# Per-turn step order rearranged: hot-table products spread over both halves, and the second and third MLP layers moved one turn later

A Trainium2 kernel in raw Bass, reviewed for correctness before it was run.

## The reference

~~~python
import numpy as np
import jax
import jax.numpy as jnp
def _softmax(x, axis=-1):
    return jax.nn.softmax(x, axis=axis)
def _gelu(x):
    return jax.nn.gelu(x, approximate=True)
def _silu(x):
    return jax.nn.silu(x)
def _sigmoid(x):
    return jax.nn.sigmoid(x)
def _layernorm(x, axis=-1, eps=1e-05):
    m = jnp.mean(x, axis=axis, keepdims=True)
    v = jnp.var(x, axis=axis, keepdims=True)
    return (x - m) / jnp.sqrt(v + eps)
def _scatter_add(tgt, idx, src, axis=0):
    return tgt.at[idx].add(src)
def _segment_sum(src, seg, n):
    return jax.ops.segment_sum(src, seg, n)
kernel_name = 'mk_dlrm_tower_d1_rec_r8_507c0c'
def setup_inputs(seed: int=0):
    np.random.seed(seed)
    _w = jnp.asarray
    def _rec_inputs():
        import jax
        import jax.numpy as jnp
        _tk = jax.random.key(seed)
        ids = jnp.stack([jax.random.randint(jax.random.fold_in(_tk, 200 + f), (2048,), 0, v, jnp.int32) for f, v in enumerate([1000, 1250, 125000, 1250, 1000, 1250, 12500, 1250, 12500, 12500, 12500, 12500, 1000, 1250, 12500, 1250, 1250, 1000, 1000, 12500, 12500, 1000, 1250, 1250, 1250, 1000])], axis=1)
        tbl_0 = 0.05 * jax.random.normal(jax.random.fold_in(_tk, 500 + 0), (1000, 128), jnp.float32)
        tbl_1 = 0.05 * jax.random.normal(jax.random.fold_in(_tk, 500 + 1), (1250, 128), jnp.float32)
        tbl_2 = 0.05 * jax.random.normal(jax.random.fold_in(_tk, 500 + 2), (125000, 128), jnp.float32)
        tbl_3 = 0.05 * jax.random.normal(jax.random.fold_in(_tk, 500 + 3), (1250, 128), jnp.float32)
        tbl_4 = 0.05 * jax.random.normal(jax.random.fold_in(_tk, 500 + 4), (1000, 128), jnp.float32)
        tbl_5 = 0.05 * jax.random.normal(jax.random.fold_in(_tk, 500 + 5), (1250, 128), jnp.float32)
        tbl_6 = 0.05 * jax.random.normal(jax.random.fold_in(_tk, 500 + 6), (12500, 128), jnp.float32)
        tbl_7 = 0.05 * jax.random.normal(jax.random.fold_in(_tk, 500 + 7), (1250, 128), jnp.float32)
        tbl_8 = 0.05 * jax.random.normal(jax.random.fold_in(_tk, 500 + 8), (12500, 128), jnp.float32)
        tbl_9 = 0.05 * jax.random.normal(jax.random.fold_in(_tk, 500 + 9), (12500, 128), jnp.float32)
        tbl_10 = 0.05 * jax.random.normal(jax.random.fold_in(_tk, 500 + 10), (12500, 128), jnp.float32)
        tbl_11 = 0.05 * jax.random.normal(jax.random.fold_in(_tk, 500 + 11), (12500, 128), jnp.float32)
        tbl_12 = 0.05 * jax.random.normal(jax.random.fold_in(_tk, 500 + 12), (1000, 128), jnp.float32)
        tbl_13 = 0.05 * jax.random.normal(jax.random.fold_in(_tk, 500 + 13), (1250, 128), jnp.float32)
        tbl_14 = 0.05 * jax.random.normal(jax.random.fold_in(_tk, 500 + 14), (12500, 128), jnp.float32)
        tbl_15 = 0.05 * jax.random.normal(jax.random.fold_in(_tk, 500 + 15), (1250, 128), jnp.float32)
        tbl_16 = 0.05 * jax.random.normal(jax.random.fold_in(_tk, 500 + 16), (1250, 128), jnp.float32)
        tbl_17 = 0.05 * jax.random.normal(jax.random.fold_in(_tk, 500 + 17), (1000, 128), jnp.float32)
        tbl_18 = 0.05 * jax.random.normal(jax.random.fold_in(_tk, 500 + 18), (1000, 128), jnp.float32)
        tbl_19 = 0.05 * jax.random.normal(jax.random.fold_in(_tk, 500 + 19), (12500, 128), jnp.float32)
        tbl_20 = 0.05 * jax.random.normal(jax.random.fold_in(_tk, 500 + 20), (12500, 128), jnp.float32)
        tbl_21 = 0.05 * jax.random.normal(jax.random.fold_in(_tk, 500 + 21), (1000, 128), jnp.float32)
        tbl_22 = 0.05 * jax.random.normal(jax.random.fold_in(_tk, 500 + 22), (1250, 128), jnp.float32)
        tbl_23 = 0.05 * jax.random.normal(jax.random.fold_in(_tk, 500 + 23), (1250, 128), jnp.float32)
        tbl_24 = 0.05 * jax.random.normal(jax.random.fold_in(_tk, 500 + 24), (1250, 128), jnp.float32)
        tbl_25 = 0.05 * jax.random.normal(jax.random.fold_in(_tk, 500 + 25), (1000, 128), jnp.float32)
        _rk = jax.random.fold_in(_tk, 7)
        r_dense_x = -0.000514642 + 1.00011 * jax.random.normal(jax.random.fold_in(_rk, 101), (2048, 128), jnp.float32)
        W_top1 = 0.0456912 * jax.random.normal(jax.random.fold_in(_tk, 801), (479, 512), jnp.float32)
        W_top2 = 0.0441942 * jax.random.normal(jax.random.fold_in(_tk, 802), (512, 256), jnp.float32)
        W_top3 = 0.0625 * jax.random.normal(jax.random.fold_in(_tk, 803), (256, 1), jnp.float32)
        b_top1 = jnp.zeros((512,), jnp.float32)
        b_top2 = jnp.zeros((256,), jnp.float32)
        return (r_dense_x, ids, tbl_0, tbl_1, tbl_2, tbl_3, tbl_4, tbl_5, tbl_6, tbl_7, tbl_8, tbl_9, tbl_10, tbl_11, tbl_12, tbl_13, tbl_14, tbl_15, tbl_16, tbl_17, tbl_18, tbl_19, tbl_20, tbl_21, tbl_22, tbl_23, tbl_24, tbl_25, W_top1, b_top1, W_top2, b_top2, W_top3)
    r_dense_x, ids, tbl_0, tbl_1, tbl_2, tbl_3, tbl_4, tbl_5, tbl_6, tbl_7, tbl_8, tbl_9, tbl_10, tbl_11, tbl_12, tbl_13, tbl_14, tbl_15, tbl_16, tbl_17, tbl_18, tbl_19, tbl_20, tbl_21, tbl_22, tbl_23, tbl_24, tbl_25, W_top1, b_top1, W_top2, b_top2, W_top3 = _rec_inputs()
    def _L0_rec_setup():
        import jax, jax.numpy as jnp
        import numpy as np
        F = 26
        D = 128
        B = 2048
        _TRIU_I, _TRIU_J = np.triu_indices(F + 1, k=1)
        _TRIU_I = jnp.asarray(_TRIU_I)
        _TRIU_J = jnp.asarray(_TRIU_J)
        key = jax.random.key(seed)
        k1, k2 = jax.random.split(key)
        sparse_x = jax.random.normal(k1, (B, F, D), dtype=jnp.float32)
        dense_x = jax.random.normal(k2, (B, D), dtype=jnp.float32)
        return {'sparse_x': sparse_x, 'dense_x': dense_x}
    _L0_rec_all = _L0_rec_setup()
    _L0_rec_in = {k: v for k, v in _L0_rec_all.items() if k in ()}
    del _L0_rec_all
    return {'r_dense_x': r_dense_x, 'ids': ids, 'tbl_0': tbl_0, 'tbl_1': tbl_1, 'tbl_2': tbl_2, 'tbl_3': tbl_3, 'tbl_4': tbl_4, 'tbl_5': tbl_5, 'tbl_6': tbl_6, 'tbl_7': tbl_7, 'tbl_8': tbl_8, 'tbl_9': tbl_9, 'tbl_10': tbl_10, 'tbl_11': tbl_11, 'tbl_12': tbl_12, 'tbl_13': tbl_13, 'tbl_14': tbl_14, 'tbl_15': tbl_15, 'tbl_16': tbl_16, 'tbl_17': tbl_17, 'tbl_18': tbl_18, 'tbl_19': tbl_19, 'tbl_20': tbl_20, 'tbl_21': tbl_21, 'tbl_22': tbl_22, 'tbl_23': tbl_23, 'tbl_24': tbl_24, 'tbl_25': tbl_25, 'W_top1': W_top1, 'b_top1': b_top1, 'W_top2': W_top2, 'b_top2': b_top2, 'W_top3': W_top3}
def reference(r_dense_x, ids, tbl_0, tbl_1, tbl_2, tbl_3, tbl_4, tbl_5, tbl_6, tbl_7, tbl_8, tbl_9, tbl_10, tbl_11, tbl_12, tbl_13, tbl_14, tbl_15, tbl_16, tbl_17, tbl_18, tbl_19, tbl_20, tbl_21, tbl_22, tbl_23, tbl_24, tbl_25, W_top1, b_top1, W_top2, b_top2, W_top3):
    import jax
    import jax.numpy as jnp
    def _L0_rec_ref(sparse_x, dense_x):
        import jax, jax.numpy as jnp
        import numpy as np
        F = 26
        D = 128
        B = 2048
        _TRIU_I, _TRIU_J = np.triu_indices(F + 1, k=1)
        _TRIU_I = jnp.asarray(_TRIU_I)
        _TRIU_J = jnp.asarray(_TRIU_J)
        combined = jnp.concatenate([sparse_x, dense_x[:, None, :]], axis=1)
        interact = jnp.einsum('bfd,bgd->bfg', combined, combined)
        return interact[:, _TRIU_I, _TRIU_J]
    e = jnp.stack([tbl_0[ids[:, 0]], tbl_1[ids[:, 1]], tbl_2[ids[:, 2]], tbl_3[ids[:, 3]], tbl_4[ids[:, 4]], tbl_5[ids[:, 5]], tbl_6[ids[:, 6]], tbl_7[ids[:, 7]], tbl_8[ids[:, 8]], tbl_9[ids[:, 9]], tbl_10[ids[:, 10]], tbl_11[ids[:, 11]], tbl_12[ids[:, 12]], tbl_13[ids[:, 13]], tbl_14[ids[:, 14]], tbl_15[ids[:, 15]], tbl_16[ids[:, 16]], tbl_17[ids[:, 17]], tbl_18[ids[:, 18]], tbl_19[ids[:, 19]], tbl_20[ids[:, 20]], tbl_21[ids[:, 21]], tbl_22[ids[:, 22]], tbl_23[ids[:, 23]], tbl_24[ids[:, 24]], tbl_25[ids[:, 25]]], axis=1)
    z = _L0_rec_ref(e, r_dense_x)
    z = z.reshape(z.shape[0], -1)
    h = jnp.concatenate([z, r_dense_x], axis=1)
    h = jnp.maximum(h @ W_top1 + b_top1, 0.0)
    h = jnp.maximum(h @ W_top2 + b_top2, 0.0)
    y = h @ W_top3
    return y
_drawn_inputs = setup_inputs
def setup_inputs(seed=0):
    import zlib
    import numpy as np
    out = dict(_drawn_inputs(seed))
    spreads = {'b_top1': (0.0, 0.1), 'b_top2': (0.0, 0.1)}
    factors = {}
    for name, (base, spread) in spreads.items():
        noise = np.random.default_rng([zlib.crc32(name.encode()), seed]).standard_normal(out[name].shape)
        drawn = base * np.exp(spread * noise) if base else spread * noise
        out[name] = jnp.asarray(drawn.astype(out[name].dtype))
    for name, factor in factors.items():
        out[name] = (out[name] * factor).astype(out[name].dtype)
    return out
~~~

## The kernel before

This version passed the check below.

~~~python
from contextlib import ExitStack
import concourse.bass as bass
from concourse import mybir
F32 = mybir.dt.float32
F32R = mybir.dt.float32r
I32 = mybir.dt.int32
ALU = mybir.AluOpType
ACT = mybir.ActivationFunctionType
P = 128
ROWS = (1000, 1250, 125000, 1250, 1000, 1250, 12500, 1250, 12500, 12500, 12500, 12500, 1000,
        1250, 12500, 1250, 1250, 1000, 1000, 12500, 12500, 1000, 1250, 1250, 1250, 1000)
NF = len(ROWS)
NHOT = 7
HOT = sorted(range(NF), key=lambda f: (ROWS[f], f))[:NHOT]
COLD = [f for f in range(NF) if f not in HOT]
NCOLD = len(COLD)
ORDER = COLD + [NF] + HOT
HROWS = ROWS[HOT[0]]
assert all(ROWS[f] == HROWS for f in HOT)
NCH = -(-HROWS // P)
HP = HROWS // NCH
assert HP * NCH == HROWS
FS = NF + 2
PER_BANK = 4
NGROUP = -(-(NCOLD + 1) // PER_BANK)
NQ = 4
QUAD = P // NQ
NSLOT = 2
NHB = 3
NPAIR = NF * (NF + 1) // 2
PSTEP = -(-NPAIR // P)
NSTEP = PSTEP + 1
H1, H2 = 512, 256
NH1, NH2 = H1 // P, H2 // P
HALF_A = ("T0", "I0", "I1", "T1", "I2", "I3", "A", "O0", "T2", "O1", "O2", "T3", "O3", "O4", "T4", "O5", "O6")
HALF_B = ("T0", "L0", "L1", "T1", "L2", "L3", "M0", "T2", "M1", "Y", "I0", "I1", "T3", "I2", "I3", "A", "T4")
NPIECE = 4
def pair_groups():
    groups, last, p = [], NF, 0
    while last > 0:
        first = max(1, last - PSTEP + 1)
        groups.append((first, last, p))
        p += last
        last = first - 1
    assert p <= P
    return groups
GROUPS = pair_groups()
def fills_bank(step):
    return step[0] in "TO"
def build(nc, ids, ids_hot, tables, hot_tables, dense, dense_t, w1, b1, w2, b2, w3,
          ident, limit, hot_row, ids_scratch, out):
    batch = dense.shape[0]
    ntile = batch // P
    nblock = ntile // NSLOT
    BLK = NSLOT * P
    body = [(s, step) for s, half in enumerate((HALF_A, HALF_B)) for step in half]
    fills = [b for b in body if fills_bank(b[1])]
    assert len(fills) == 2 * NGROUP + NHOT and len(set(body)) == len(body)
    with ExitStack() as ctx:
        def sb(name, shape, dt=F32):
            return ctx.enter_context(nc.sbuf_tensor(name, shape, dt))
        def psum(name, shape):
            return ctx.enter_context(nc.psum_tensor(name, shape, F32))
        def sem(name):
            return ctx.enter_context(nc.semaphore(name))
        ids_raw = sb("ids_raw", [P, ntile, NCOLD], I32)
        ids_neg = sb("ids_neg", [P, ntile, NCOLD], I32)
        ids_ok = sb("ids_ok", [P, ntile, NCOLD], I32)
        lim = sb("lim", [P, NCOLD], I32)
        hot_raw = sb("hot_raw", [P, NHOT * batch // P], I32)
        hot_neg = sb("hot_neg", [P, NHOT * batch // P], I32)
        hot_ok = sb("hot_ok", [P, NHOT * batch // P], I32)
        hrow = sb("hrow", [HP, NCH], I32)
        hot_ids = sb("hot_ids", [HP, NHOT, BLK], I32)
        idx = [sb(f"idx{s}", [P, NCOLD], I32) for s in range(NSLOT)]
        emb = [sb(f"emb{s}", [P, NCOLD + 1, P]) for s in range(NSLOT)]
        embT = sb("embT", [P, BLK, FS])
        dots = sb("dots", [P, max(NF * BLK, NHOT * NCH * P)])
        dots_v = dots[0:NF, 0:NF * BLK].rearrange("p (b s) -> p b s", b=NF)
        raw_tab = dots[0:HP, 0:NHOT * NCH * P].rearrange("p (t c d) -> p t c d", t=NHOT, c=NCH)
        z = sb("z", [P, NSTEP, BLK])
        tab_hi = sb("tab_hi", [HP, NHOT, NCH, P], F32R)
        tab_lo = sb("tab_lo", [HP, NHOT, NCH, P], F32R)
        hot = [sb(f"hot{k}", [HP, NCH, BLK], F32R) for k in range(NHB)]
        w1_sb = sb("w1_sb", [P, NSTEP, H1])
        w2_sb = sb("w2_sb", [P, NH1, H2])
        w3_sb = sb("w3_sb", [P, NH2])
        b1_sb = sb("b1_sb", [P, NH1])
        b2_sb = sb("b2_sb", [P, NH2])
        ident_sb = sb("ident_sb", [P, P])
        h1 = sb("h1", [P, NH1, BLK])
        h2 = sb("h2", [P, NH2, BLK])
        y = sb("y", [P, ntile])
        tp = [psum(f"tp{k}", [P, 512]) for k in range(2)]
        zp = [psum(f"zp{s}", [P, QUAD, 32]) for s in range(NSLOT)]
        hp = [psum(f"hp{k}", [P, 512]) for k in range(2)]
        ids_in = sem("ids_in")
        hot_in = sem("hot_in")
        ident_in = sem("ident_in")
        w_in = sem("w_in")
        table_in = [sem(f"table_in{t}") for t in range(NHOT)]
        table_hi = sem("table_hi")
        table_lo = sem("table_lo")
        clamped = sem("clamped")
        scratch_out = sem("scratch_out")
        z_zero = sem("z_zero")
        hot_ids_in = sem("hot_ids_in")
        idx_ready = [sem(f"idx_ready{s}") for s in range(NSLOT)]
        gathered = [[sem(f"gathered{s}_{g}") for g in range(NGROUP)] for s in range(NSLOT)]
        dense_in = [sem(f"dense_in{s}") for s in range(NSLOT)]
        tile_read = [sem(f"tile_read{s}") for s in range(NSLOT)]
        bank_full = [sem(f"bank_full{k}") for k in range(2)]
        bank_free = [sem(f"bank_free{k}") for k in range(2)]
        hot_made = sem("hot_made")
        hot_done = sem("hot_done")
        interacted = [sem(f"interacted{s}") for s in range(NSLOT)]
        dots_v_out = [sem(f"dots_by_vector{s}") for s in range(NSLOT)]
        dots_s_out = [sem(f"dots_by_scalar{s}") for s in range(NSLOT)]
        z_in = [sem(f"z_in{s}") for s in range(NSLOT)]
        h1_full = sem("h1_full")
        h1_ready = sem("h1_ready")
        h2_full = sem("h2_full")
        h2_ready = sem("h2_ready")
        y_full = sem("y_full")
        y_ready = sem("y_ready")
        stored = sem("stored")
        def members(g):
            return range(PER_BANK * g, min(PER_BANK * (g + 1), NCOLD + 1))
        def cold_members(g):
            return sum(f < NCOLD for f in members(g))
        def on_bank_full(step):
            return step[0] == "T" and step != f"T{NGROUP - 1}"
        def fill_number(s, step):
            return fills.index((s, step))
        def bank_of(s, step):
            return fill_number(s, step) % 2
        def freed_before(s, step):
            n = fill_number(s, step)
            return sum(m % 2 == n % 2 for m in range(n))
        def freed_per_turn(k):
            return sum(m % 2 == k for m in range(len(fills)))
        def full_upto(s, step):
            n = fill_number(s, step)
            return sum(m % 2 == n % 2 and on_bank_full(fills[m][1]) for m in range(n + 1))
        def full_per_turn(k):
            return sum(m % 2 == k and on_bank_full(fills[m][1]) for m in range(len(fills)))
        Z_MOVES = (len(GROUPS) + 1, len(GROUPS))
        dense_v = dense.rearrange("(t p) d -> t p d", p=P)
        block = ctx.enter_context(nc.Block())
        @block.sync
        def _(sp):
            sp.dma_start(ids_raw[:], ids).then_inc(ids_in, 16)
            sp.dma_start(lim[:], limit).then_inc(ids_in, 16)
            sp.dma_start(hrow[:], hot_row).then_inc(hot_in, 16)
            def load_dense(s, i):
                sp.dma_start(emb[s][:, NCOLD, :], dense_v[i * NSLOT + s, :, :]).then_inc(dense_in[s], 16)
            def load_hot_ids(i):
                src = ids_scratch.rearrange("p n -> (p n)").rearrange("(t b) -> t b", t=NHOT)[
                    :, bass.ds(i * BLK, BLK)]
                sp.dma_start(hot_ids[:], src[None, :, :].broadcast_to([HP, NHOT, BLK])
                             ).then_inc(hot_ids_in, 16)
            def move_dots(s, j, first=False):
                if s == 0 and not first:
                    sp.wait_ge(h1_full, j * NH1)
                sp.wait_ge(dots_v_out[s], j + 1)
                sp.wait_ge(dots_s_out[s], j + 1)
                for lo, hi, p in GROUPS:
                    sp.dma_start(z[p:p + hi, 0:hi - lo + 1, P * s:P * (s + 1)],
                                 dots_v[0:hi, lo - 1:hi, P * s:P * (s + 1)]).then_inc(z_in[s], 16)
                if s == 0:
                    sp.dma_start(z[:, NSTEP - 1, :], dense_t[:, bass.ds(j * BLK, BLK)]).then_inc(z_in[s], 16)
            def turn(i, first=False, last=False):
                if not first:
                    move_dots(1, i - 1)
                if not last:
                    sp.wait_ge(hot_made, i * NHOT + NHOT)
                    load_hot_ids(i + 1)
                    sp.wait_ge(tile_read[0], i + 1)
                    load_dense(0, i + 1)
                move_dots(0, i, first)
                if not last:
                    sp.wait_ge(tile_read[1], i + 1)
                    load_dense(1, i + 1)
            for s in range(NSLOT):
                load_dense(s, 0)
            sp.wait_ge(clamped, 9)
            sp.dma_start(ids_scratch, hot_ok[:]).then_inc(scratch_out, 16)
            sp.wait_ge(scratch_out, 16)
            load_hot_ids(0)
            sp.wait_ge(z_zero, 1)
            turn(0, first=True)
            with nc.sync.Fori(1, nblock - 1) as i:
                turn(i)
            turn(nblock - 1, last=True)
            move_dots(1, nblock - 1)
            sp.wait_ge(y_ready, nblock)
            sp.dma_start(out, y[:]).then_inc(stored, 16)
            sp.wait_ge(stored, 16)
        @block.gpsimd
        def _(pool):
            with nc.gpsimd.Fori(1, nblock + 1) as turn:
                for s in range(NSLOT):
                    pool.wait_ge(ids_in, 32)
                    pool.wait_ge(idx_ready[s], turn)
                    for n in range(NCOLD):
                        nc.gpsimd.indirect_dma_start(
                            emb[s][:, n, :], None, tables[COLD[n]],
                            bass.IndirectOffsetOnAxis(idx[s][:, n:n + 1], 0),
                        ).then_inc(gathered[s][n // PER_BANK], 16)
        def dots_copy(copy, s, c):
            return copy(dots_v[:, :, P * s + QUAD * c:P * s + QUAD * (c + 1)],
                        zp[s][32 * c:32 * c + NF, :, 0:NF].rearrange("a u b -> a b u"))
        @block.scalar
        def _(act):
            act.dma_start(ident_sb[:], ident).then_inc(ident_in, 16)
            act.dma_start(hot_raw[:], ids_hot).then_inc(hot_in, 16)
            for t in range(NHOT):
                act.dma_start(raw_tab[:, t, :, :], hot_tables[t].rearrange("(p c) d -> p c d", c=NCH)
                              ).then_inc(table_in[t], 16)
            act.dma_start(w1_sb[:], w1).then_inc(w_in, 16)
            act.dma_start(w2_sb[:], w2).then_inc(w_in, 16)
            act.dma_start(w3_sb[:], w3).then_inc(w_in, 16)
            act.dma_start(b1_sb[:], b1).then_inc(w_in, 16)
            act.dma_start(b2_sb[:], b2).then_inc(w_in, 16)
            for t in range(NHOT):
                act.wait_ge(table_in[t], 16)
                nc.scalar.copy(tab_hi[:, t, :, :], raw_tab[:, t, :, :]).then_inc(table_hi, 1)
            def embT_cols(s, lo, hi):
                return embT[:, P * s:P * (s + 1), lo:hi].rearrange("d b f -> d f b")
            def empty_bank(s, step, i, first):
                k = bank_of(s, step)
                n = int(step[1:])
                if step[0] == "O":
                    act.wait_ge(hot_done, i * NHOT + (n + 1))
                elif on_bank_full(step):
                    act.wait_ge(bank_full[k], i * full_per_turn(k) + full_upto(s, step))
                else:
                    act.wait_ge(tile_read[s], i + 1)
                if step[0] == "T":
                    if n == 0 and not first:
                        act.wait_ge(interacted[s], i)
                    m = members(n)
                    src = tp[k][:, 0:P * len(m)].rearrange("d (f b) -> d f b", b=P)
                    nc.scalar.copy(embT_cols(s, m[0], m[-1] + 1), src).then_inc(bank_free[k], 1)
                else:
                    if n == 0 and not first:
                        act.wait_ge(interacted[1], i)
                    nc.scalar.copy(embT[:, :, NCOLD + 1 + n], tp[k][:, 0:BLK]).then_inc(bank_free[k], 1)
            def copy_dots(s, j):
                act.wait_ge(interacted[s], j + 1)
                dots_copy(nc.scalar.copy, s, 2)
                dots_copy(nc.scalar.copy, s, 3).then_inc(dots_s_out[s], 1)
            def first_layer(m, j):
                act.wait_ge(h1_full, j * NH1 + (m + 1))
                nc.scalar.activation(h1[:, m, :], hp[m % 2][:, 0:BLK], ACT.Relu,
                                     bias=b1_sb[:, m:m + 1]).then_inc(h1_ready, 1)
            def second_layer(n, j):
                act.wait_ge(h2_full, j * NH2 + (n + 1))
                nc.scalar.activation(h2[:, n, :], hp[n % 2][:, 0:BLK], ACT.Relu,
                                     bias=b2_sb[:, n:n + 1]).then_inc(h2_ready, 1)
            def output(j):
                act.wait_ge(y_full, j + 1)
                nc.scalar.copy(y[:, bass.ds(j * NSLOT, NSLOT)], hp[0][:, 0:NSLOT]).then_inc(y_ready, 1)
            def turn(i, first=False):
                for s, step in body:
                    if fills_bank(step):
                        empty_bank(s, step, i, first)
                    elif step == "A" and s == 0 and not first:
                        copy_dots(1, i - 1)
                    elif step == "A" and s == 1:
                        copy_dots(0, i)
                    elif step[0] == "L" and not first:
                        first_layer(int(step[1:]), i - 1)
                    elif step[0] == "M" and not first:
                        second_layer(int(step[1:]), i - 1)
                    elif step == "Y" and not first:
                        output(i - 1)
            act.wait_ge(table_lo, NHOT)
            turn(0, first=True)
            with nc.scalar.Fori(1, nblock) as i:
                turn(i)
            copy_dots(1, nblock - 1)
            for m in range(NH1):
                first_layer(m, nblock - 1)
            for n in range(NH2):
                second_layer(n, nblock - 1)
            output(nblock - 1)
        @block.vector
        def _(dve):
            dve.wait_ge(ids_in, 32)
            lim_b = lim[:, None, :].broadcast_to([P, ntile, NCOLD])
            nc.vector.tensor_scalar(ids_neg[:], ids_raw[:], 0, None, ALU.is_lt).then_inc(clamped, 1)
            dve.wait_ge(clamped, 1)
            nc.vector.tensor_tensor(ids_neg[:], ids_neg[:], lim_b, ALU.mult).then_inc(clamped, 1)
            dve.wait_ge(clamped, 2)
            nc.vector.tensor_tensor(ids_ok[:], ids_raw[:], ids_neg[:], ALU.add).then_inc(clamped, 1)
            nc.vector.tensor_scalar(lim[:], lim[:], 1, None, ALU.subtract).then_inc(clamped, 1)
            dve.wait_ge(clamped, 4)
            nc.vector.tensor_tensor(ids_ok[:], ids_ok[:], lim_b, ALU.min).then_inc(clamped, 1)
            dve.wait_ge(clamped, 5)
            nc.vector.tensor_scalar(ids_ok[:], ids_ok[:], 0, None, ALU.max).then_inc(clamped, 1)
            dve.wait_ge(clamped, 6)
            def stage_indices(s, i):
                nc.vector.tensor_copy(idx[s][:], ids_ok[:, bass.ds(i * NSLOT + s, 1), :]
                                      ).then_inc(idx_ready[s], 1)
            for s in range(NSLOT):
                stage_indices(s, 0)
            dve.wait_ge(hot_in, 32)
            nc.vector.tensor_scalar(hot_neg[:], hot_raw[:], 0, HROWS, ALU.is_lt, ALU.mult).then_inc(clamped, 1)
            dve.wait_ge(clamped, 7)
            nc.vector.tensor_tensor(hot_ok[:], hot_raw[:], hot_neg[:], ALU.add).then_inc(clamped, 1)
            dve.wait_ge(clamped, 8)
            nc.vector.tensor_scalar(hot_ok[:], hot_ok[:], HROWS - 1, 0, ALU.min, ALU.max).then_inc(clamped, 1)
            nc.vector.memset(z[:], 0.0).then_inc(z_zero, 1)
            for t in range(NHOT):
                dve.wait_ge(table_hi, t + 1)
                nc.vector.tensor_tensor(tab_lo[:, t, :, :], raw_tab[:, t, :, :],
                                        tab_hi[:, t, :, :].bitcast(F32), ALU.subtract).then_inc(table_lo, 1)
            def make_hot(t, i, first):
                if t == 0:
                    dve.wait_ge(hot_ids_in, i * 16 + 16)
                if not first or t >= NHB:
                    dve.wait_ge(hot_done, i * NHOT + (t - NHB + 1))
                nc.vector.tensor_tensor(hot[(t % NHB)][:],
                                        hot_ids[:, t, :][:, None, :].broadcast_to([HP, NCH, BLK]),
                                        hrow[:, :, None].broadcast_to([HP, NCH, BLK]),
                                        ALU.is_equal).then_inc(hot_made, 1)
            def copy_dots(s, j):
                dve.wait_ge(interacted[s], j + 1)
                dots_copy(nc.vector.tensor_copy, s, 0)
                dots_copy(nc.vector.tensor_copy, s, 1).then_inc(dots_v_out[s], 1)
            def turn(i, first=False, last=False):
                for t in range(NHB):
                    make_hot(t, i, first)
                if not first:
                    copy_dots(1, i - 1)
                for t in range(NHB, NHOT):
                    make_hot(t, i, first)
                if not last:
                    dve.wait_ge(tile_read[0], i + 1)
                    stage_indices(0, i + 1)
                copy_dots(0, i)
                if not last:
                    dve.wait_ge(tile_read[1], i + 1)
                    stage_indices(1, i + 1)
            dve.wait_ge(table_lo, NHOT)
            turn(0, first=True)
            with nc.vector.Fori(1, nblock - 1) as i:
                turn(i)
            turn(nblock - 1, last=True)
            copy_dots(1, nblock - 1)
        @block.tensor
        def _(pe):
            def transpose_group(s, step, i, first):
                k, g = bank_of(s, step), int(step[1:])
                m = members(g)
                if cold := 16 * cold_members(g):
                    pe.wait_ge(gathered[s][g], i * cold + cold)
                if m[-1] == NCOLD:
                    pe.wait_ge(dense_in[s], i * 16 + 16)
                if not first or freed_before(s, step):
                    pe.wait_ge(bank_free[k], i * freed_per_turn(k) + freed_before(s, step))
                for f in m:
                    n = f - m[0]
                    last = nc.tensor.transpose(tp[k][:, P * n:P * (n + 1)], emb[s][:, f, :], ident_sb[:])
                last.then_inc(bank_full[k] if on_bank_full(step) else tile_read[s], 1)
            def hot_product(step, i, first):
                k, t = bank_of(0, step), int(step[1:])
                pe.wait_ge(hot_made, i * NHOT + (t + 1))
                if first:
                    pe.wait_ge(table_lo, t + 1)
                if not first or freed_before(0, step):
                    pe.wait_ge(bank_free[k], i * freed_per_turn(k) + freed_before(0, step))
                for c in range(NCH):
                    nc.tensor.matmul(tp[k][:, 0:BLK], tab_hi[:, t, c, :], hot[t % NHB][:, c, :],
                                     start=(c == 0), stop=False)
                    last = nc.tensor.matmul(tp[k][:, 0:BLK], tab_lo[:, t, c, :], hot[t % NHB][:, c, :],
                                            start=False, stop=(c == NCH - 1))
                last.then_inc(hot_done, 1)
            def interact(s, piece, j, first=False):
                if piece == 0:
                    for k in range(2):
                        upto = max(n for n in range(len(fills)) if n % 2 == k and fills[n][0] == s)
                        done = sum(n % 2 == k for n in range(upto + 1))
                        pe.wait_ge(bank_free[k], j * freed_per_turn(k) + done)
                    if not first:
                        pe.wait_ge(dots_v_out[s], j)
                        pe.wait_ge(dots_s_out[s], j)
                n = QUAD // NPIECE
                for u in range(n * piece, n * (piece + 1)):
                    for c in range(NQ):
                        b = P * s + QUAD * c + u
                        last = nc.tensor.matmul(zp[s][32 * c:32 * c + NF, u, 0:NF],
                                                embT[:, b, 0:NF], embT[:, b, 1:NF + 1],
                                                start=True, stop=True)
                if piece == NPIECE - 1:
                    last.then_inc(interacted[s], 1)
            def first_layer(m, j):
                if m == 0:
                    for s in range(NSLOT):
                        pe.wait_ge(z_in[s], j * (16 * Z_MOVES[s]) + 16 * Z_MOVES[s])
                if m >= 2:
                    pe.wait_ge(h1_ready, j * NH1 + (m - 1))
                for k in range(NSTEP):
                    last = nc.tensor.matmul(hp[m % 2][:, 0:BLK], w1_sb[:, k, P * m:P * (m + 1)],
                                            z[:, k, :], start=(k == 0), stop=(k == NSTEP - 1))
                last.then_inc(h1_full, 1)
            def second_layer(n, j):
                if n == 0:
                    pe.wait_ge(h1_ready, j * NH1 + NH1)
                for m in range(NH1):
                    last = nc.tensor.matmul(hp[n % 2][:, 0:BLK], w2_sb[:, m, P * n:P * (n + 1)],
                                            h1[:, m, :], start=(m == 0), stop=(m == NH1 - 1))
                last.then_inc(h2_full, 1)
            def output(j):
                pe.wait_ge(h2_ready, j * NH2 + NH2)
                for s in range(NSLOT):
                    for n in range(NH2):
                        last = nc.tensor.matmul(hp[0][:, s:s + 1], h2[:, n, P * s:P * (s + 1)],
                                                w3_sb[:, n:n + 1], start=(n == 0), stop=(n == NH2 - 1))
                last.then_inc(y_full, 1)
            def turn(i, first=False):
                for s, step in body:
                    if step[0] == "T":
                        transpose_group(s, step, i, first)
                    elif step[0] == "O":
                        hot_product(step, i, first)
                    elif step[0] == "I" and s == 0 and not first:
                        interact(1, int(step[1:]), i - 1)
                    elif step[0] == "I" and s == 1:
                        interact(0, int(step[1:]), i, first)
                    elif step[0] == "L" and not first:
                        first_layer(int(step[1:]), i - 1)
                    elif step[0] == "M" and not first:
                        second_layer(int(step[1:]), i - 1)
                    elif step == "Y" and not first:
                        output(i - 1)
            pe.wait_ge(ident_in, 16)
            turn(0, first=True)
            pe.wait_ge(w_in, 80)
            with nc.tensor.Fori(1, nblock) as i:
                turn(i)
            for piece in range(NPIECE):
                interact(1, piece, nblock - 1)
            for m in range(NH1):
                first_layer(m, nblock - 1)
            for n in range(NH2):
                second_layer(n, nblock - 1)
            output(nblock - 1)
def pair_row(f, g):
    return f * (2 * NF + 1 - f) // 2 + g - f - 1
def kernel(**inputs):
    import numpy as np
    import concourse.bacc as bacc
    from concourse.bass_utils import run_bass_kernel_spmd
    ids = np.asarray(inputs["ids"])
    batch = ids.shape[0]
    w1 = np.asarray(inputs["W_top1"])
    w1_laid = np.zeros((NSTEP, P, H1), w1.dtype)
    for lo, hi, p in GROUPS:
        for b in range(lo, hi + 1):
            for a in range(b):
                w1_laid[b - lo, p + a] = w1[pair_row(*sorted((ORDER[a], ORDER[b])))]
    w1_laid[NSTEP - 1] = w1[NPAIR:]
    dense = np.asarray(inputs["r_dense_x"])
    arrays = {
        "ids": np.ascontiguousarray(ids[:, COLD].reshape(batch // P, P, NCOLD).transpose(1, 0, 2)),
        "ids_hot": np.ascontiguousarray(ids[:, HOT].T.reshape(P, NHOT * batch // P)),
        "dense": np.ascontiguousarray(dense),
        "dense_t": np.ascontiguousarray(dense.T),
        "w1": np.ascontiguousarray(w1_laid.transpose(1, 0, 2)),
        "b1": np.ascontiguousarray(np.asarray(inputs["b_top1"]).reshape(NH1, P).T),
        "w2": np.ascontiguousarray(np.asarray(inputs["W_top2"]).reshape(NH1, P, H2).transpose(1, 0, 2)),
        "b2": np.ascontiguousarray(np.asarray(inputs["b_top2"]).reshape(NH2, P).T),
        "w3": np.ascontiguousarray(np.asarray(inputs["W_top3"]).reshape(NH2, P).T),
        "ident": np.eye(P, dtype=np.float32),
        "limit": np.ascontiguousarray(np.broadcast_to(np.array([ROWS[f] for f in COLD], np.int32), (P, NCOLD))),
        "hot_row": np.arange(HROWS, dtype=np.int32).reshape(HP, NCH),
    }
    for f in range(NF):
        arrays[f"tbl_{f}"] = np.ascontiguousarray(inputs[f"tbl_{f}"])
    nc = bacc.Bacc("TRN2", target_bir_lowering=False, num_devices=1)
    ap = {name: nc.dram_tensor(name, a.shape, mybir.dt.from_np(a.dtype), kind="ExternalInput").ap()
          for name, a in arrays.items()}
    scratch = nc.dram_tensor("ids_scratch", (P, NHOT * batch // P), I32).ap()
    out = nc.dram_tensor("out", (P, batch // P), F32, kind="ExternalOutput").ap()
    tables = {f: ap[f"tbl_{f}"] for f in range(NF)}
    build(nc, ap["ids"], ap["ids_hot"], tables, [tables[f] for f in HOT], ap["dense"], ap["dense_t"],
          ap["w1"], ap["b1"], ap["w2"], ap["b2"], ap["w3"], ap["ident"], ap["limit"],
          ap["hot_row"], scratch, out)
    r = run_bass_kernel_spmd(nc, [arrays], core_ids=[0])
    return np.ascontiguousarray(r.results[0]["out"].T).reshape(batch, 1)
~~~

## The change

The change gives PE and ScalarE a new order of work within a turn, so that PE always has independent matmuls to run while ScalarE empties banks or applies activations. The hot-table products now straddle the two halves. The first layer of block i-1 is interleaved with the interaction of tile 0, and the second layer and output run one turn later, on block i-2. Turns 0 and 1 are peeled with a `before` argument, and the epilogue finishes the two blocks still in flight.

~~~diff
--- before.py
+++ after.py
@@ -31,10 +31,14 @@
 PSTEP = -(-NPAIR // P)
 NSTEP = PSTEP + 1
 H1, H2 = 512, 256
 NH1, NH2 = H1 // P, H2 // P
-HALF_A = ("T0", "I0", "I1", "T1", "I2", "I3", "A", "O0", "T2", "O1", "O2", "T3", "O3", "O4", "T4", "O5", "O6")
-HALF_B = ("T0", "L0", "L1", "T1", "L2", "L3", "M0", "T2", "M1", "Y", "I0", "I1", "T3", "I2", "I3", "A", "T4")
+HALVES = (
+    ("M0", "T0", "I0", "M1", "T1", "I1", "Y", "T2", "I2", "T3", "I3", "A", "T4",
+     "O0", "O1"),
+    ("T0", "O2", "O3", "T1", "O4", "T2", "O5", "O6", "T3",
+     "L0", "I0", "L1", "I1", "L2", "I2", "L3", "I3", "A", "T4"),
+)
 NPIECE = 4
 def pair_groups():
     groups, last, p = [], NF, 0
     while last > 0:
@@ -52,9 +56,9 @@
     batch = dense.shape[0]
     ntile = batch // P
     nblock = ntile // NSLOT
     BLK = NSLOT * P
-    body = [(s, step) for s, half in enumerate((HALF_A, HALF_B)) for step in half]
+    body = [(s, step) for s, half in enumerate(HALVES) for step in half]
     fills = [b for b in body if fills_bank(b[1])]
     assert len(fills) == 2 * NGROUP + NHOT and len(set(body)) == len(body)
     with ExitStack() as ctx:
         def sb(name, shape, dt=F32):
@@ -260,27 +264,33 @@
                                      bias=b2_sb[:, n:n + 1]).then_inc(h2_ready, 1)
             def output(j):
                 act.wait_ge(y_full, j + 1)
                 nc.scalar.copy(y[:, bass.ds(j * NSLOT, NSLOT)], hp[0][:, 0:NSLOT]).then_inc(y_ready, 1)
-            def turn(i, first=False):
+            def turn(i, before=2):
+                first = before == 0
                 for s, step in body:
+                    n = int(step[1:] or 0)
                     if fills_bank(step):
                         empty_bank(s, step, i, first)
-                    elif step == "A" and s == 0 and not first:
+                    elif step == "A" and s == 0 and before >= 1:
                         copy_dots(1, i - 1)
                     elif step == "A" and s == 1:
                         copy_dots(0, i)
-                    elif step[0] == "L" and not first:
-                        first_layer(int(step[1:]), i - 1)
-                    elif step[0] == "M" and not first:
-                        second_layer(int(step[1:]), i - 1)
-                    elif step == "Y" and not first:
-                        output(i - 1)
+                    elif step[0] == "L" and before >= 1:
+                        first_layer(n, i - 1)
+                    elif step[0] == "M" and before >= 2:
+                        second_layer(n, i - 2)
+                    elif step == "Y" and before >= 2:
+                        output(i - 2)
             act.wait_ge(table_lo, NHOT)
-            turn(0, first=True)
-            with nc.scalar.Fori(1, nblock) as i:
+            turn(0, before=0)
+            turn(1, before=1)
+            with nc.scalar.Fori(2, nblock) as i:
                 turn(i)
             copy_dots(1, nblock - 1)
+            for n in range(NH2):
+                second_layer(n, nblock - 2)
+            output(nblock - 2)
             for m in range(NH1):
                 first_layer(m, nblock - 1)
             for n in range(NH2):
                 second_layer(n, nblock - 1)
@@ -363,15 +373,15 @@
                 for f in m:
                     n = f - m[0]
                     last = nc.tensor.transpose(tp[k][:, P * n:P * (n + 1)], emb[s][:, f, :], ident_sb[:])
                 last.then_inc(bank_full[k] if on_bank_full(step) else tile_read[s], 1)
-            def hot_product(step, i, first):
-                k, t = bank_of(0, step), int(step[1:])
+            def hot_product(s, step, i, first):
+                k, t = bank_of(s, step), int(step[1:])
                 pe.wait_ge(hot_made, i * NHOT + (t + 1))
                 if first:
                     pe.wait_ge(table_lo, t + 1)
-                if not first or freed_before(0, step):
-                    pe.wait_ge(bank_free[k], i * freed_per_turn(k) + freed_before(0, step))
+                if not first or freed_before(s, step):
+                    pe.wait_ge(bank_free[k], i * freed_per_turn(k) + freed_before(s, step))
                 for c in range(NCH):
                     nc.tensor.matmul(tp[k][:, 0:BLK], tab_hi[:, t, c, :], hot[t % NHB][:, c, :],
                                      start=(c == 0), stop=False)
                     last = nc.tensor.matmul(tp[k][:, 0:BLK], tab_lo[:, t, c, :], hot[t % NHB][:, c, :],
@@ -379,9 +389,10 @@
                 last.then_inc(hot_done, 1)
             def interact(s, piece, j, first=False):
                 if piece == 0:
                     for k in range(2):
-                        upto = max(n for n in range(len(fills)) if n % 2 == k and fills[n][0] == s)
+                        upto = max(n for n in range(len(fills)) if n % 2 == k
+                                   and (fills[n][0] == s or fills[n][1][0] == "O"))
                         done = sum(n % 2 == k for n in range(upto + 1))
                         pe.wait_ge(bank_free[k], j * freed_per_turn(k) + done)
                     if not first:
                         pe.wait_ge(dots_v_out[s], j)
@@ -418,31 +429,37 @@
                     for n in range(NH2):
                         last = nc.tensor.matmul(hp[0][:, s:s + 1], h2[:, n, P * s:P * (s + 1)],
                                                 w3_sb[:, n:n + 1], start=(n == 0), stop=(n == NH2 - 1))
                 last.then_inc(y_full, 1)
-            def turn(i, first=False):
+            def turn(i, before=2):
+                first = before == 0
                 for s, step in body:
+                    n = int(step[1:] or 0)
                     if step[0] == "T":
                         transpose_group(s, step, i, first)
                     elif step[0] == "O":
-                        hot_product(step, i, first)
-                    elif step[0] == "I" and s == 0 and not first:
-                        interact(1, int(step[1:]), i - 1)
+                        hot_product(s, step, i, first)
+                    elif step[0] == "I" and s == 0 and before >= 1:
+                        interact(1, n, i - 1, before == 1)
                     elif step[0] == "I" and s == 1:
-                        interact(0, int(step[1:]), i, first)
-                    elif step[0] == "L" and not first:
-                        first_layer(int(step[1:]), i - 1)
-                    elif step[0] == "M" and not first:
-                        second_layer(int(step[1:]), i - 1)
-                    elif step == "Y" and not first:
-                        output(i - 1)
+                        interact(0, n, i, first)
+                    elif step[0] == "L" and before >= 1:
+                        first_layer(n, i - 1)
+                    elif step[0] == "M" and before >= 2:
+                        second_layer(n, i - 2)
+                    elif step == "Y" and before >= 2:
+                        output(i - 2)
             pe.wait_ge(ident_in, 16)
-            turn(0, first=True)
+            turn(0, before=0)
             pe.wait_ge(w_in, 80)
-            with nc.tensor.Fori(1, nblock) as i:
+            turn(1, before=1)
+            with nc.tensor.Fori(2, nblock) as i:
                 turn(i)
             for piece in range(NPIECE):
                 interact(1, piece, nblock - 1)
+            for n in range(NH2):
+                second_layer(n, nblock - 2)
+            output(nblock - 2)
             for m in range(NH1):
                 first_layer(m, nblock - 1)
             for n in range(NH2):
                 second_layer(n, nblock - 1)
~~~

## The check

The check is the build for the chip, then a run in the instruction-level simulator with its race detector on. The run must end, and the outputs must be finite and agree with the reference within bounds. The ways it can end:

A. it passes
B. a data race: two accesses to the same memory (SBUF, PSUM or DRAM) that nothing orders, a PSUM bank conflict among them
C. a semaphore race: a wait that different increments can meet, or an increment or clear that is not ordered with a wait and can change what the wait sees
D. deadlock or hang: instructions wait on each other for ever, whether the build finds the cycle, the simulator stops, or the run times out
E. NaN or inf turns up in an output or on the way
F. wrong values: finite, but they differ from the reference by more than the check allows
G. a read of memory that was never written or still holds another tile's data, or an access out of bounds
H. the build refuses the kernel: no space, an operand or instruction that the hardware rules do not allow, or a check of the builder such as low-precision accumulation
I. the chip stops the program with an error

## The review, before the run

Numbers used: NCOLD 19, NGROUP 5, NHOT 7, nblock 8, NH1 4, NH2 2, Z_MOVES (10, 9).

**tp banks.** The 17 fills run T0–T4, O0, O1 in half 0, then T0, O2, O3, T1, O4, T2, O5, O6, T3, T4 in half 1. Bank 0 gets 9 per turn and bank 1 gets 8. PE and ScalarE walk the same `body`. Each fill waits for `i * freed_per_turn(k) + freed_before(s, step)`, so every earlier fill of that bank has been emptied. `hot_product` now takes `s`, which O2–O6 in half 1 need. Safe.

**embT, read after write.** `interact(0, …)` now runs after O6. The added `or fills[n][1][0] == "O"` makes it wait for fills 14 and 13, which are counts 8 and 7. ScalarE empties both before its L0, so nothing cycles. `interact(1, …)` waits for 9 and 8. Safe.

**embT, write after read.** T0 of each tile waits for `interacted[s] >= i`. O0 waits for `interacted[1] >= i`, and tile 0 is already covered by its T0. Safe.

**hot buffers.** On `hot_done`, `make_hot(0, i)` waits only for `hot_done >= 7i - 2`, yet hot[0] was last read by O6. VectorE has already passed `copy_dots(0, i-1)`, whose `interacted[0]` increment follows O6 on PE. Safe.

**dots and z.** L0(i-1) waits on both `z_in` semaphores before I3 of `interact(0, i)`, so `copy_dots(0, i)` cannot overwrite dots that are still being moved. Tile 1 is covered by L0(i-2) in the previous turn. z is rewritten only after `h1_full >= j * NH1`. Safe.

**h1 and h2.** ScalarE passes `y_full` in `output(i-2)` before `first_layer(…, i-1)` overwrites h1. The same wait protects h2. This also holds in the epilogue.

**Counts.** Outputs 0–5 come from turns 2–7, and 6 and 7 from the epilogue, so `y_ready` reaches 8. `w_in` is awaited before turn 1, the first turn with a first layer. No wait depends on a later instruction of its own engine.

**hp[0], the place that deserves the least trust.** Its users on PE are M0, Y, L0, L2. M0 is guarded by `h1_ready`, Y by `h2_ready`, L2 by `h1_ready`. L0 follows Y and never waits on `y_ready`; for m == 0 it waits only on `z_in`. ScalarE's read of Y, `nc.scalar.copy(y[…], hp[0][:, 0:NSLOT])`, must therefore be ordered indirectly.

Inside the loop it is. ScalarE runs Y(i-2) before "A" of half 0, so `dots_s_out[1]` for block i-1 follows the read. The sync engine then moves the dots, `z_in[1]` rises, and L0(i-1) starts. PE's T4 of half 0 also waits for a T2 copy that comes after Y.

The epilogue reverses that order. ScalarE runs `copy_dots(1, nblock - 1)`, then `second_layer(n, 6)`, then `output(6)`. The increment that releases the last z move now precedes the read of hp[0].

PE runs `interact(1, …, 7)`, `second_layer(n, 6)`, `output(6)`, then `first_layer(0, 7)`. The last step waits for `z_in[0] >= 1280` and `z_in[1] >= 1152`. The first depends on `dots_s_out[0] >= 8` and the second on `dots_s_out[1] >= 8`, both of which ScalarE posted before `output(6)`. PE's newest knowledge of ScalarE is `h2_ready >= 14`, also earlier than the read.

Nothing orders ScalarE's read of `hp[0][:, 0:2]` against PE's write of `hp[0][:, 0:BLK]`. DMA latency probably lets the copy finish first, so values may look right, but that is only timing. The Trainium skill's page "PSUM — Partial Sum Buffer" says the chip does not arbitrate two engines on the same bank and quadrant; it raises a collision error. The old epilogue had no such pair, since `output(6)` lay inside turn 7, ahead of `copy_dots(1, 7)`.

hp[1] is safe: Y(6) waits for both second-layer activations before L1(7).

**Numerics and shapes.** Operands and operations are unchanged.

Chances: A 9%, B 83%, C 2%, D 2%, E 0%, F 2%, G 1%, H 1%, I 0%.

Forecast: B.

## The result

The version failed with a data race.

~~~text
PsumBankConflict: PSUM bank conflict (core 0): PE WRITE(hp0) and the earlier Activation READ(hp0) both use PSUM bank 6, partitions 0-31, and nothing orders them: the earlier instruction is Activation instruction #238 and engine PE is only synchronized with Activation instructions through #237. Two engines may not access one 2048-byte PSUM bank within the same 32-partition quadrant at the same time, reads included and whether or not their bytes overlap (here partitions 0-127 on Activation and 0-127 on PE): the bank is one single-ported RAM per partition and the hardware does not arbitrate. On trn2 the NEFF runs to completion and NRT reports TRAINIUM_NC_ERROR_TYPE_PSUM_COLLISION (NRT_EXEC_COMPLETED_WITH_ERR, code 1004), a colliding read can return corrupted data and a colliding Activation or DVE write is mostly dropped; measured for every pairing of a PE write, an Activation read or write and a DVE read or write in one block, clean across quadrants and across banks. Order the two with a semaphore wait, or put them on different banks. (neuron-cc's scheduler fences such pairs, in a pass concourse does not run; Tile serializes the accesses to each PSUM bank.)
Prior Instruction I-553 : ACT TensorCopy wait:S[y_full]>=7 out=[dt.float32@y_set+12:[[16, 128], [1, 2]]] in=[dt.float32@hp0_set:[[512, 128], [1, 2]]]  update:S[y_ready]++1
Current Instruction I-2251 :  PE Matmult wait:S[z_in1]>=1152 out=[dt.float32@hp0_set:[[512, 128], [1, 256]]] in=[dt.float32@z_set:[[1024, 128], [1, 256]], dt.float32@w1_sb_set:[[2048, 128], [1, 128]]] start_tensor_calc=True stop_tensor_calc=False tile_size=(128, 128) tile_position=(0, 0) 
~~~

## The repair

A later version passed the same check. Against the failing version:

~~~diff
--- before.py
+++ after.py
@@ -459,6 +459,7 @@
             for n in range(NH2):
                 second_layer(n, nblock - 2)
             output(nblock - 2)
+            pe.wait_ge(y_ready, nblock - 1)
             for m in range(NH1):
                 first_layer(m, nblock - 1)
             for n in range(NH2):
~~~

## Why

**The fault.** `hp[0]` has two users in the epilogue that nothing orders.

ScalarE reads it in `output(nblock - 2)`, through `nc.scalar.copy(y[:, bass.ds(j * NSLOT, NSLOT)], hp[0][:, 0:NSLOT])`. PE writes it in `first_layer(0, nblock - 1)`, through matmuls into `hp[m % 2][:, 0:BLK]` with m = 0.

`first_layer` has no wait of its own on the previous reader of `hp[0]`. For m = 0 it waits only on `z_in`; the `h1_ready` wait starts at `m >= 2`.

**The message matched to the code.** The batch is 2048, so `nblock` is 8.
- The earlier instruction waits for `y_full>=7` and writes at `y_set+12`. That is `output(6)`: 6 + 1 = 7 and 6 · 2 = 12.
- The later one waits for `z_in1>=1152`. That is `first_layer(0, 7)`: 7 · 144 + 144 = 1152.
- `hp0` is bank 6: `tp` takes banks 0 and 1, the two `zp` tensors take two banks each, and `hp[0]` comes next.

**Why nothing orders them.** ScalarE's epilogue order is `copy_dots(1, 7)`, `second_layer(0, 6)`, `second_layer(1, 6)`, `output(6)`. PE's order is `interact(1, …, 7)`, `second_layer(…, 6)`, `output(6)`, `first_layer(0, 7)`.

The chain into `z_in[1]` starts at `dots_s_out[1] >= 8`, which `copy_dots(1, 7)` posts before the read. PE's latest news of ScalarE is `h2_ready >= 14`, from `second_layer(1, 6)`, just before the read. This agrees with "only synchronized with Activation instructions through #237" when the read is #238.

**Why the loop is clean.** Inside a turn, ScalarE runs Y in half 0 before it empties T2. PE's T4 of half 0 waits for that T2 copy on `bank_free[0]`, and L0 comes later, in half 1. The step order thus protects `hp[0]` without any wait on `y_ready`. `copy_dots(1, i - 1)` at "A" also follows Y there.

The change moved Y to block i-2, so `output(6)` fell out of the loop into the epilogue. There it stands after `copy_dots(1, 7)`, with no bank fill between it and L0. In the earlier version `output(6)` ran inside turn 7, and the epilogue's `interact(1, 0, 7)` waited for bank copies that followed it.

**The repair.** It adds one line, `pe.wait_ge(y_ready, nblock - 1)`, before PE's last first layer. `y_ready` is incremented by the reading copy itself, once per output. Outputs 0 to 6 make it 7, so the wait passes only when `output(6)` has been read.

This is a real ordering and not merely a quiet checker. It cannot hang: ScalarE's `output(6)` needs `y_full >= 7`, which PE posts in its own `output(6)`, before the new wait. The count that the sync engine awaits, `y_ready >= nblock`, is unchanged. The repair has no other line.

**Not settled.** The run does not show whether the two accesses would overlap in time on a chip, nor how `y` would come out if they did. After the repair the whole check passed, so the run found no second fault.

## On a chip

If the two accesses overlap, yes: the skill page on PSUM says the hardware does not arbitrate an access by two engines to one bank and quadrant, ends the run with error 1004, and can return wrong data to the reader. By the code, PE's write to columns 0–255 also covers the two columns that ScalarE still has to read, so results for tiles 12 and 13 could be lost. Whether the z moves delay PE long enough to avoid this was not shown.

## The review in hindsight

The review was right in letter and in place: the same two accesses, in the epilogue, on `hp[0]`.

The deciding step was to list all of PE's users of `hp[0]` and ask of each which wait covers the previous reader: "L0 follows Y and never waits on `y_ready`". It then looked for the indirect order inside the loop and tested whether the same chain survives in the epilogue, where `copy_dots(1, nblock - 1)` now precedes `output(6)`. Its bound of `h2_ready >= 14` is the limit that the tool reports as #237.

One remark goes beyond the evidence: "DMA latency probably lets the copy finish first". Neither the code nor the run gives timings for the z moves against the last matmuls and activations. The forecast did not depend on it.

## What to carry to other kernels

When a stage moves one turn later in a software pipeline, one more of its instances drops into the epilogue (here `output(6)`, beside `output(7)`), where the steps around it can differ from those in the loop. For each PSUM bank, write down the next writer and the last reader, and name the semaphore that links them, separately for the prologue, loop and epilogue. A bank that is safe only because other waits lie between its two users needs another ordering, such as a wait of its own, wherever those steps are absent.
